# A change to a kernel

A Trainium2 kernel in raw Bass. Each change is traced through the code before it is run; then its result is given, and at the end why.

## The inputs

The reference program's inputs, by name, type and shape:

~~~text
x: float32 [3125, 256]
src: int32 [100000]
dst: int32 [100000]
edge_attr_64: float32 [100000, 64]
edge_weight: float32 [100000]
L0_gnn_W1: float32 [256, 256]
L0_gnn_att_src1: float32 [4, 64]
L0_gnn_att_dst1: float32 [4, 64]
L0_gnn_b1: float32 [256]
L0_gnn_W2: float32 [256, 256]
L0_gnn_att_src2: float32 [4, 64]
L0_gnn_att_dst2: float32 [4, 64]
L0_gnn_b2: float32 [256]
L1_gnn_Wq: float32 [256, 256]
L1_gnn_bq: float32 [256]
L1_gnn_Wk: float32 [256, 256]
L1_gnn_bk: float32 [256]
L1_gnn_Wv: float32 [256, 256]
L1_gnn_bv: float32 [256]
L2_gnn_W: float32 [320, 256]
L2_gnn_b: float32 [256]
L2_gnn_gamma: float32 [256]
L2_gnn_beta: float32 [256]
L3_gnn_W: float32 [4, 256, 64]
L3_gnn_a_self: float32 [4, 64]
L3_gnn_a_neigh: float32 [4, 64]
L3_gnn_bias: float32 [4, 64]
~~~

## The kernel

This version passes the check below. Parts that the changes do not touch are left out, as marked.

~~~python
from contextlib import ExitStack
import concourse.bass as bass
from concourse import mybir
P = 128
ALU = mybir.AluOpType
ACT = mybir.ActivationFunctionType
F32 = mybir.dt.float32
BF16 = mybir.dt.bfloat16
I32 = mybir.dt.int32
U32 = mybir.dt.uint32
AX = mybir.AxisListType
ENG = mybir.EngineType
N, D, E, DE = 3125, 256, 100000, 64
# ... lines 14 to 16 left out
STEP = 16
# ... lines 18 to 22 left out
UC = -(-U // P)
# ... lines 24 to 26 left out
TAIL = -(-(-(-E // P) + NB - 1 - (TURNS - 1) * STEP) // QUAD)
# ... lines 28 to 30 left out
MASKW = 3 * P + 1
BUFS = 3
SOON = 3
LATER = T // HALF * (HALF - SOON)
# ... lines 35 to 40 stand in the diff
        self.sem, self.n = sem, 0
    def up(self, instruction, by=1):
        instruction.then_inc(self.sem, by)
        self.n += by
# ... lines 45 to 47 left out
def gnn_kernel(nc, x_in, src_in, dst_in, attr_in, ew_in, W1, as1, ad1, b1, W2, as2, ad2, b2, Wq, bq, Wk, bk, Wv, bv,
               L2W, L2b, L2g, L2be, L3W, L3as, L3an, L3b, out, upto=99, dumps=None):
    ctx = ExitStack()
    def sb(name, shape, dt=F32, c=ctx):
        return c.enter_context(nc.sbuf_tensor(name, shape, dt))
# ... lines 53 to 57 left out
    class Phase:
# ... lines 59 to 61 left out
        def sem(self, name):
            s = nc.alloc_semaphore(f"{name}_{taken[0]}")
            self.sems.append(s)
            return s
        def end(self):
            nc.clear_and_free_semaphores(self.sems)
            nc.all_engine_barrier()
    def keep_busy(eng, scratch, count):
        wide = scratch.shape[1] // P
        for _ in range(count):
            eng.matmul(scratch.rearrange("p (k n) -> p k n", n=P), ident16[:, :],
                       ident16[:, :].rearrange("p (k n) -> p k n", k=1).to_broadcast([P, wide, P]), start=True, stop=True)
    def copy(eng, to, of):
        return eng.tensor_scalar(to, of, 1.0, None, ALU.mult)
    def flat(ap):
        return ap.rearrange("(a b) -> a b", a=1)
    ident = sb("ident", [P, P])
# ... lines 79 to 113 left out
    def sort_by_source():
        BLOCKS = T // HALF
        with ExitStack() as c:
# ... lines 117 to 121 left out
            with ExitStack() as c1:
                lo_e = sb("lo_e", [P, T], BF16, c1)
                hi_e = sb("hi_e", [P, T], F32, c1)
                def setup():
# ... lines 126 to 130 left out
                    with ExitStack() as c:
# ... lines 132 to 142 left out
                        with nc.Block() as block:
# ... lines 144 to 181 left out
                            def _(eng):
                                eng.wait_ge(chain, 9)
                                for k in range(5 * UC):
# ... lines 185 to 189 left out
                                    of = raw["w"][:, ch, :] if pl == 2 else planes[:, pl, ch, :]
                                    transpose_block(eng, pt[:, k % 4, 0:TR], of).then_inc(turned, 1)
# ... lines 192 to 221 left out
                with ExitStack() as c2:
                    ohl = sb("cnt_lo", [P, 2, P, HALF], BF16, c2)
                    digits = sb("cnt_digits", [P, P, HALF], BF16, c2)
                    totals = sb("cnt_totals", [P, NB, BLOCKS], F32, c2)
# ... lines 226 to 231 left out
                    sums = ps("cnt_sums", [P, 2, 512], c2)
# ... lines 233 to 305 left out
            V = ["lot", "base", "pick0", "place0", "rest", "pick1", "place1", "pos", "now"]
            A = ["high", "keep1", "keep0", "recs"]
            M = ["rank0", "compare1", "rank1", "compare0"]
            lrow_in = [ph.sem(f"rnk_rows{h}") for h in range(2)]
            landed = [ph.sem(f"rnk_landed{h}") for h in range(2)]
            vec, act, mat, told, freed, made, packed, saved = (ph.sem(n) for n in (
# ... lines 312 to 496 left out
        done = 0
        def __init__(self, name, ph, c, count, turns=1):
# ... lines 499 to 521 left out
        od = order[o]
# ... lines 523 to 767 left out
    def renew(tag, kind, mats, w_ap, vecs=(), guard=0.0, b_aps=(), scores=None, gathered=None, stores=(), columns=None,
              addend=None, counted=None, scatter=0, pad=0):
        M = len(mats)
        H = 8 if kind == "dot_add" else 4
# ... lines 772 to 775 left out
        CW = F + 2 if gat else F + 1
        width = D + 8 if scores else D
        SETS = 3 if M == 1 else 2
        with ExitStack() as c:
            W = sb(f"rn_w_{tag}", [P, 2, M * width], F32, c)
# ... lines 781 to 783 left out
            R = sb(f"rn_r_{tag}", [P, max(1, len(vecs)), D], F32, c)
# ... lines 785 to 816 left out
            PIECE = 5
            full = N // P
            slot = lambda b, m: (b % SETS) * M + m
            with nc.Block() as block:
                @block.vector
                def _(eng):
                    st = Steps(vec)
                    def did(name, b, ins):
                        st.up(ins)
                        mark[name, b] = st.n
# ... lines 827 to 863 left out
                        did("both", b, eng.tensor_tensor(agg(b), agg(b), by_head(node_a[:, b, 0:D]), ALU.add))
# ... lines 865 to 906 left out
                    def out_of(b, m):
                        if m == 0:
                            eng.wait_ge(done, b + 1)
                        if counted == m:
                            to = per_head(mats[m][:, b, 0:D + 8], 8, D // 8)
# ... lines 912 to 1012 left out
                def _(eng):
                    moving.feed(eng, 0, 0)
                    if kind is None:
# ... lines 1016 to 1022 left out
                        eng.dma_start(x_sb[0:N - full * P, full, :], x_in[full * P:N, :]).then_inc(given[NB // PIECE - 1], 16)
                    for dst, src in w_ap:
                        eng.dma_start(dst(W), src).then_inc(wl, 16)
                    for j, b in enumerate(b_aps):
                        eng.dma_start(B[:, j, :], flat(b).to_broadcast([P, D])).then_inc(wl, 16)
                    for j, v in enumerate(vecs):
                        eng.dma_start(R[:, j, :], v.to_broadcast([P, D])).then_inc(wl, 16)
                    if addend is not None:
                        eng.dma_start(beta_in[:, :], addend.to_broadcast([P, D])).then_inc(wl, 16)
# ... lines 1032 to 1038 left out
                    for b in range(NB):
                        if scores:
                            eng.wait_ge(evac, b + 1)
                        else:
                            eng.wait_ge(vec, mark[f"out{M - 1}", b])
# ... lines 1044 to 1087 left out
                def _(eng):
# ... lines 1089 to 1096 left out
                    def project(b):
                        eng.wait_ge(relued, 2 * b + 2)
                        if b >= SETS:
                            if scores:
                                eng.wait_ge(evac, b - SETS + 1)
                            else:
                                eng.wait_ge(vec, mark[f"out{M - 1}", b - SETS])
# ... lines 1104 to 1116 left out
    def leave(tag, vec_, guard):
        H, F = 4, DE
        PIECE = 5
        full = N // P
        with ExitStack() as c:
# ... lines 1122 to 1126 left out
            with nc.Block() as block:
# ... lines 1128 to 1150 left out
                def _(eng):
                    eng.dma_start(B[:, :], vec_.to_broadcast([P, D])).then_inc(loaded, 16)
                    for b in range(0, NB, PIECE):
                        eng.wait_ge(vec, mark[b])
                        end = min(b + PIECE, full)
                        eng.dma_start(out[b * P:end * P, :].rearrange("(b p) d -> p b d", p=P), x_sb[:, b:end, :])\
                            .then_inc(written, 16)
                    eng.dma_start(out[full * P:N, :], x_sb[0:N - full * P, full, :]).then_inc(written, 16)
# ... lines 1159 to 1166 left out
    class Ops:
# ... lines 1168 to 1171 left out
        def at(self, name, turn):
            return (turn.n + self.lead) * len(self.names) + self.place[name]
        def skip(self, *names):
            for n in names:
                assert self.names[self.k] == n, (self.names[self.k], n)
                self.k = (self.k + 1) % len(self.names)
                self.behind += 1
        def did(self, name, instruction):
            assert self.names[self.k] == name, (self.names[self.k], name)
            instruction.then_inc(self.sem, 1 + self.behind)
            self.k, self.behind = (self.k + 1) % len(self.names), 0
        def settle(self, eng):
            eng.sem_inc(self.sem, self.behind)
            self.behind = 0
    def attend(tag, o, table, kind, scatter=0):
        od = order[o]
        H, F = 4, D // 4
        own_max = kind == "self"
        KX = 2 if own_max else 1
        C = 4 * KX
        CW = F + KX
        W = H * CW
        R = H * STEP
        EX = KX * P
        FIRST, BRK = (0, P) if own_max else (None, 0)
        WEIGHT = None if own_max else P + 1
# ... lines 1198 to 1220 stand in the diff
            parts = sb(f"at_parts_{tag}", [P, 3, C, STEP], F32, c)
            logits = sb(f"at_log_{tag}", [R, 3, P], F32, c)
            tops = sb(f"at_tops_{tag}", [R, P], F32, c)
            fwd = sb(f"at_fwd_{tag}", [R, P], F32, c)
# ... lines 1225 to 1236 stand in the diff
            hot = sb(f"at_hot_{tag}", [P, 2, QUAD, P], F32, c)
            rows = sb(f"at_rows_{tag}", [P, 2, QUAD, H, CW], F32, c)
            pause = sb(f"at_pause_{tag}", [P, 2, QUAD, 2 * P], F32, c)
            po = ps(f"at_po_{tag}", [P, 4, 512], c)
            pb_bank = ps(f"at_pb_{tag}", [P, 512], c)
            pb = pb_bank[:, 0:STEP * 3 * C].rearrange("p (u k c) -> p u k c", u=STEP, k=3)
            spare_b = pb_bank[:, 3 * P:4 * P]
            ta = ps(f"at_ta_{tag}", [P, 512], c)
            tt = ps(f"at_tt_{tag}", [P, 512], c)
            pe = ps(f"at_pe_{tag}", [P, KX * R + 2 * H], c)
# ... lines 1247 to 1255 stand in the diff
                "at_vector", "at_scalar", "at_tensor", "at_fed", "at_told", "at_cleared"))
            landed = [[ph.sem(f"at_landed{s}_{q}") for q in range(4)] for s in range(BUFS)]
            idx_in = [ph.sem(f"at_idx_in{s}") for s in range(BUFS)]
            nrel_in = [ph.sem(f"at_nrel_in{s}") for s in range(BUFS)]
# ... lines 1260 to 1266 stand in the diff
                step(Turn(0, 0), False, True, True)
                with eng.Fori(0, LAPS - 1) as i:
                    for k in range(1, BUFS + 1):
# ... lines 1270 to 1273 left out
            with nc.Block() as block:
                @block.sync
                def _(eng):
                    units_of = lambda t: bass.ds(t.n * STEP, STEP)
                    def feed_idx(t):
                        eng.dma_start(idx[:, t.slot, :], od["oth"][:, units_of(t)]).then_inc(idx_in[t.slot], 16)
                    def feed_nrel(t):
                        eng.dma_start(nrel[:, t.slot, :], od["nrel"][:, units_of(t)]).then_inc(nrel_in[t.slot], 16)
                    def feed_masks(t):
# ... lines 1283 to 1294 stand in the diff
                    for k in range(BUFS):
# ... lines 1296 to 1301 stand in the diff
                    for h in range(2):
                        eng.wait_ge(act, s.at(f"hot_r{h}", Turn(0, -1)))
                        feed_rows(Turn(0, 1), h)
                    def step(t, first):
                        if not first:
                            eng.wait_ge(vec, v.at("shrink", t.plus(-1)))
# ... lines 1308 to 1311 left out
                        eng.wait_ge(mat, m.at("scores", t))
# ... lines 1313 to 1328 left out
                def _(eng):
                    def gather(t, quads):
                        eng.wait_ge(idx_in[t.slot], t.lap * 16 + 16)
                        for q in range(quads):
                            eng.wait_ge(paused, t.n * STEP + (q * QUAD + QUAD))
                            eng.wait_ge(vec, v.at(f"rows{q}", t.plus(-2)))
                            eng.sem_inc(fed, 1)
                            for j in range(QUAD):
# ... lines 1337 to 1341 left out
                                eng.memset(pause[:, q % 2, j, :], 0.0).then_inc(paused, 1)
                    eng.sem_inc(paused, 2 * QUAD)
                    with eng.Fori(0, LAPS - 1) as i:
                        for k in range(BUFS):
                            gather(Turn(i, k), STEP // QUAD)
                    for k in range(BUFS):
                        gather(Turn(LAPS - 1, k), STEP // QUAD if k < BUFS - 1 else TAIL)
                    if moving:
                        moving.send(eng, 0, 0, range(scatter))
# ... lines 1351 to 1361 stand in the diff
                    def step(t, sums, scores, spreads, short=False):
                        a = t.plus(-1)
                        quads = TAIL if short and not scores else STEP // QUAD
                        brk = masks[:, t.slot, BRK:BRK + P]
                        brk_after = masks[:, t.slot, BRK + P:BRK:-1]
                        tops_in = tops[:, :] if own_max else logits[:, 1, :]
                        gs = []
                        def groups(first, count):
                            if sums:
                                gs.extend(nc.values_load_multi_w_load_instructions(
                                    od["gof"][0:1, bass.ds(a.n * STEP + first, count)], engines=[ENG.DVE], min_val=0, max_val=NB,
                                    skip_runtime_bounds_check_because="the table is clamped to NB on the chip")[1])
                        groups(0, 1)
                        def add(*us):
                            for u in us:
                                if not sums or u >= quads * QUAD:
                                    v.skip(f"add{u}")
                                    continue
                                eng.wait_ge(mat, m.at(f"mm{u}", t))
                                done("rescale" if u < 2 else f"add{u - 2}", t)
                                to = acc2[:, u % 2, bass.ds(gs[u], 1), 0:W]
                                v.did(f"add{u}", eng.tensor_tensor(to, to, po[:, u % 4:u % 4 + 1, 0:W], ALU.add))
                        def weigh_rows(q):
                            if not sums or q >= quads:
                                return v.skip(f"rows{q}")
                            us = slice(q * QUAD, (q + 1) * QUAD)
                            v.did(f"rows{q}", eng.tensor_tensor(
                                rows[:, q % 2, :, :, 0:F],
                                ring[:, a.slot * STEP + q * QUAD:a.slot * STEP + (q + 1) * QUAD, 0:D]
                                .rearrange("p u (h f) -> p u h f", h=H),
                                pe[:, 0:R].rearrange("p (h u) -> p h u", h=H)[:, :, us].rearrange("p h u -> p u h")
                                .rearrange("p u (h o) -> p u h o", o=1).to_broadcast([P, QUAD, H, F]), ALU.mult))
                        if sums:
                            done("factor", a)
                            to = acc2[:, :, bass.ds(gs[0], 1), 0:W].rearrange("p a o (h f) -> p (a o) h f", h=H)
                            v.did("rescale", eng.tensor_tensor(to, to, factor.rearrange("p (a h o) -> p a h o", a=1, o=1).to_broadcast([P, 2, H, CW]),
                                                               ALU.mult))
                            eng.wait_ge(act, s.at("alphas", a))
                        else:
                            v.skip("rescale")
                        weigh_rows(0)
                        groups(1, quads * QUAD - 1)
                        if scores:
                            eng.wait_ge(mat, m.at("scores", t))
                            eng.wait_ge(act, s.at("own", a))
                            v.did("y", eng.tensor_tensor(logits[:, 1, :], scores_in, logits[:, 0, :], ALU.add))
                            done("y", t)
# ... lines 1409 to 1415 stand in the diff
                                done("withself", t)
                            else:
# ... lines 1418 to 1467 stand in the diff
                            v.did("under", eng.tensor_tensor(
                                less[:, 0:EX].rearrange("r (k e) -> r k e", k=KX), logits[:, 1:1 + KX, :],
                                top[:, :].rearrange("r (o e) -> r o e", o=1).to_broadcast([R, KX, P]), ALU.subtract))
                            if own_max:
# ... lines 1472 to 1481 stand in the diff
                            v.did("factor", eng.tensor_scalar(
                                factor, pe[:, KX * R:KX * R + H],
                                od["notfirst"][:, bass.ds(t.n, 1)], None, ALU.max))
                        else:
                            v.skip("factor")
                        if not sums and not scores:
# ... lines 1488 to 1492 left out
                def _(eng):
                    def step(t, sums, scores, spreads, short=False):
                        a = t.plus(-1)
                        quads = TAIL if short and not scores else STEP // QUAD
                        def reduce(q):
                            for j in range(QUAD):
                                u = q * QUAD + j
                                if not sums or q >= quads:
                                    m.skip(f"mm{u}")
                                    continue
                                if j == 0:
                                    eng.wait_ge(vec, v.at(f"rows{q}", t))
                                    eng.wait_ge(act, s.at(f"ext{q}", t))
                                eng.wait_ge(vec, v.at(f"add{u - 4}", t) if u >= 4 else v.at(f"add{u + 12}", a))
# ... lines 1507 to 1518 stand in the diff
                            eng.wait_ge(act, s.at(f"hot_r{h}", t))
                            if scores and h == 0:
                                eng.wait_ge(act, s.at("parts", a))
                            for k in range(HALF):
                                u = h * HALF + k
                                mm = eng.matmul(pb[:, u, :, :].rearrange("p k c -> p (k c)"),
                                                hot_r[:, h, k * P:(k + 1) * P],
                                                b_tab[:, bass.ds(gs[u], 1), :, 0:C].rearrange("p o k c -> p (o k) c"),
                                                start=True, stop=True)
                            m.did(f"spread{h}", mm)
                        if scores:
                            eng.wait_ge(act, s.at("picked", a))
                            if sums:
                                eng.wait_ge(vec, v.at("y", a))
                            eng.sem_inc(told, 1)
                            m.did("scores", eng.transpose(scores_in, picked[:, :, :].rearrange("p h u -> p (h u)"), ident[:, :]))
                            keep_busy(eng, spare_b, 6)
# ... lines 1536 to 1557 stand in the diff
                                eng.transpose(pe[:, k * R:(k + 1) * R], expd[:, k * P:(k + 1) * P], ident[0:R, 0:R])
                            m.did("back_turned", eng.matmul(pe[:, KX * R:KX * R + H],
                                                            expd[:, EX:EX + 1].to_broadcast([R, P]), ident[0:R, 0:R:STEP],
# ... lines 1561 to 1566 stand in the diff
                                keep_busy(eng, spare, 8)
                            eng.wait_ge(act, s.at("parts", t))
                            for k in range(3):
                                mm = eng.matmul(joined[0:C * STEP, :], parts[:, k, :, :].rearrange("p c u -> p (c u)"),
                                                ident[:, :], start=(k == 0), stop=(k == 2))
                            m.did("joined", mm)
                        else:
                            m.skip("joined")
                    run(eng, step)
                @block.scalar
                def _(eng):
                    done = lambda name, t: eng.wait_ge(act, s.at(name, t))
                    def step(t, sums, scores, spreads, short=False):
                        a = t.plus(-1)
                        quads = TAIL if short and not scores else STEP // QUAD
                        def one_hot(q, of, free):
                            if q >= quads:
                                return s.skip(f"away{q}", f"hot{q}")
                            if free is not None:
                                eng.wait_ge(mat, free)
# ... lines 1587 to 1594 left out
                        def extras(q, free):
                            if q >= quads:
                                return s.skip(f"ext{q}")
                            eng.wait_ge(mat, free)
# ... lines 1599 to 1601 left out
                        def hot_rows(h):
# ... lines 1603 to 1605 left out
                            if scores:
                                eng.wait_ge(mat, m.at(f"spread{h}", a))
# ... lines 1608 to 1627 left out
                        if scores:
                            eng.wait_ge(vec, v.at("shrink", t))
                            s.did("exp", eng.activation(expd[:, :], less[:, :], ACT.Exp))
                            eng.wait_ge(mat, m.at("back_turned", t))
                            s.did("alphas", eng.activation(al[:, :, :, :].rearrange("p k h u -> p (k h u)"), pe[:, 0:KX * R],
                                                           ACT.Copy))
                            eng.wait_ge(nrel_in[t.slot], t.lap * 16 + 16)
# ... lines 1635 to 1637 left out
                        if spreads:
                            eng.wait_ge(mat, m.at("spread1", t))
# ... lines 1640 to 1642 left out
                            for q in range(TAIL if short else STEP // QUAD):
                                eng.wait_ge(landed[n.slot][q], n.lap * 64 + 64)
                            if scores:
                                eng.wait_ge(mat, m.at("scores", t))
# ... lines 1647 to 1649 left out
                            eng.wait_ge(mat, m.at("joined", t))
# ... lines 1651 to 1657 left out
    def attend_dot(tag, o, table, k_tab, scatter):
        od = order[o]
        H, F = 8, D // 8
        CW = F + 1
        W = H * CW
        R = H * STEP
        BUF = 2
        PAIRS = STEP // 2
        EVEN = TURNS // BUF - 1
        V = ["prod0", "prod1", "rows0", "dot0", "rows1", "factor", "rescale", "prod2", "prod3", "dot1", "add0", "add1", "add2", "add3",
# ... lines 1668 to 1673 left out
        M = ["keys2", "keys3", "mm0", "mm1", "mm2", "mm3", "keys4", "keys5", "mm4", "mm5", "keys6", "keys7", "mm6", "mm7",
             "scores", "trip1", "mm8", "mm9", "trip2", "mm10", "mm11", "trip3", "mm12", "mm13",
             "trip4", "mm14", "mm15", "next0", "next1", "back_turned"]
        with ExitStack() as c:
# ... lines 1678 to 1681 left out
            totf = sb(f"ad_totf_{tag}", [1, BUF, H, STEP], F32, c)
            totb = sb(f"ad_totb_{tag}", [1, BUF, H, STEP], F32, c)
            tot_last = sb(f"ad_totl_{tag}", [1, BUF], F32, c)
# ... lines 1685 to 1688 left out
            fwd = sb(f"ad_fwd_{tag}", [R, P], F32, c)
            full = sb(f"ad_full_{tag}", [R, P], F32, c)
            bwd = sb(f"ad_bwd_{tag}", [R, P], F32, c)
            top = sb(f"ad_max_{tag}", [R, P], F32, c)
            line_f = sb(f"ad_linef_{tag}", [1, H, STEP], F32, c)
            line_b = sb(f"ad_lineb_{tag}", [1, H, STEP], F32, c)
            run_f = sb(f"ad_runf_{tag}", [1, H, STEP], F32, c)
            run_b = sb(f"ad_runb_{tag}", [1, H, STEP], F32, c)
            less = sb(f"ad_less_{tag}", [R, P + 1], F32, c)
# ... lines 1698 to 1702 left out
            tt = ps(f"ad_tt_{tag}", [P, 512], c)
            pe = ps(f"ad_pe_{tag}", [P, 512], c)
            spare = pe[:, 2 * P:4 * P]
            factor = pe[:, R + H:R + 2 * H]
            logits = tt[:, 0:P]
            row1, row3 = tt[0:1, P:P + R], tt[0:1, 2 * P:2 * P + R]
            col2, col4 = tt[0:R, 2 * P + R:2 * P + R + 1], tt[0:R, 2 * P + R + 1:2 * P + R + 2]
            row1_h, row3_h = (r.rearrange("o (h u) -> o h u", h=H) for r in (row1, row3))
            line = lambda ap: ap.rearrange("o h u -> o (h u)")
            ph = Phase()
            vec, act, mat, wtd, fed, told = (
# ... lines 1714 to 1717 left out
            masks_in = [ph.sem(f"ad_masks_in{b}") for b in range(BUF)]
# ... lines 1719 to 1731 left out
            with nc.Block() as block:
                @block.sync
                def _(eng):
                    units_of = lambda t: bass.ds(t.n * STEP, STEP)
                    def feed_idx(t):
                        eng.dma_start(idx[:, t.slot, :], od["oth"][:, units_of(t)]).then_inc(idx_in[t.slot], 16)
                    def feed_nrel(t):
                        eng.dma_start(nrel[:, t.slot, :], od["nrel"][:, units_of(t)]).then_inc(nrel_in[t.slot], 16)
                    def feed_masks(t):
                        for h in range(H):
                            eng.dma_start(masks[h * STEP:(h + 1) * STEP, t.slot, :], od["masks"][units_of(t), P:2 * P + 1])\
                                .then_inc(masks_in[t.slot], 16)
                        for w, to in ((0, totf[:, t.slot, :, 1:STEP]), (1, totb[:, t.slot, :, 0:STEP - 1])):
                            eng.dma_start(to, od["totals"][w:w + 1, bass.ds(t.n * STEP + w, STEP - 1)]
                                          .rearrange("w (o u) -> w o u", o=1).to_broadcast([1, H, STEP - 1]))\
                                .then_inc(masks_in[t.slot], 16)
                        eng.dma_start(tot_last[:, t.slot:t.slot + 1], od["totals"][0:1, bass.ds(t.n * STEP + STEP - 1, 1)])\
                            .then_inc(masks_in[t.slot], 16)
# ... lines 1750 to 1784 left out
                def _(eng):
                    def weigh_rows(q, t):
                        if q == 2:
                            eng.wait_ge(act, s.at("alphas", t.plus(-1)))
                        u = t.plus(-1).slot * STEP + q * QUAD
                        to = ring[:, u:u + QUAD, D:D + W].rearrange("p u (h f) -> p u h f", h=H)
                        g.did(f"rows{q}", eng.tensor_tensor(
                            to, to, al[:, :, (q - 2) * QUAD:(q - 1) * QUAD].rearrange("p h u -> p u h")
                            .rearrange("p u (h o) -> p u h o", o=1).to_broadcast([P, QUAD, H, CW]), ALU.mult))
# ... lines 1794 to 1822 left out
                def _(eng):
# ... lines 1824 to 1830 left out
                    def step(t, sums, scores, spreads, short=False):
                        a = t.plus(-1)
                        scored = TAIL if short else STEP // QUAD
                        quads = TAIL if short and not scores else STEP // QUAD
                        brk = masks[:, t.slot, 0:P]
# ... lines 1836 to 1842 left out
                        def add(*us):
                            for u in us:
                                if not sums or u >= quads * QUAD:
                                    v.skip(f"add{u}")
                                    continue
                                eng.wait_ge(mat, m.at(f"mm{u}", t))
                                done("rescale" if u < 2 else f"add{u - 2}", t)
                                to = acc2[:, u % 2, bass.ds(gs[u], 1), 0:W]
                                v.did(f"add{u}", eng.tensor_tensor(to, to, po[:, u % 4:u % 4 + 1, 0:W], ALU.add))
                        def weigh_rows(q):
                            if not sums:
                                return v.skip(f"rows{q}")
                            us = slice(q * QUAD, (q + 1) * QUAD)
                            to = ring[:, a.slot * STEP + q * QUAD:a.slot * STEP + (q + 1) * QUAD, D:D + W]\
                                .rearrange("p u (h f) -> p u h f", h=H)
                            v.did(f"rows{q}", eng.tensor_tensor(
                                to, to, pe[:, 0:R].rearrange("p (h u) -> p h u", h=H)[:, :, us].rearrange("p h u -> p u h")
                                .rearrange("p u (h o) -> p u h o", o=1).to_broadcast([P, QUAD, H, CW]), ALU.mult))
# ... lines 1861 to 1890 left out
                            v.did("factor", eng.tensor_scalar(
                                factor, pe[:, R:R + H],
                                od["notfirst"][:, bass.ds(a.n, 1)], None, ALU.max))
                            done("factor", t)
                            to = acc2[:, :, bass.ds(gs[0], 1), 0:W].rearrange("p a o (h f) -> p (a o) h f", h=H)
                            v.did("rescale", eng.tensor_tensor(to, to, factor.rearrange("p (a h o) -> p a h o", a=1, o=1).to_broadcast([P, 2, H, CW]),
                                                               ALU.mult))
# ... lines 1898 to 1913 left out
                            v.did("fwd", eng.tensor_tensor_scan(fwd[:, :], brk, logits, -BIG, ALU.add, ALU.max))
# ... lines 1915 to 1921 left out
                            v.did("carried", eng.tensor_tensor_scan(line(run_f[:, :, :]), line(totf[:, t.slot, :, :]),
                                                                    line(line_f[:, :, :]), -BIG, ALU.add, ALU.max))
                            done("carried", t)
                            v.did("carry", eng.scalar_tensor_tensor(
                                out=line_f[:, :, 0], in0=run_f[:, :, STEP - 1], scalar=tot_last[:, t.slot:t.slot + 1],
                                in1=row1_h[:, :, STEP - 1], op0=ALU.add, op1=ALU.max))
# ... lines 1928 to 1932 left out
                            v.did("full", eng.tensor_tensor_scan(full[:, :], brk, logits, col2, ALU.add, ALU.max))
                            done("full", t)
                            v.did("bwd", eng.tensor_tensor_scan(bwd[:, ::-1], brk_after, full[:, ::-1], -BIG,
                                                                ALU.add, ALU.max))
# ... lines 1937 to 1943 left out
                            v.did("back", eng.tensor_tensor_scan(
                                line(run_b[:, :, :])[:, ::-1], line(totb[:, t.slot, :, :])[:, ::-1],
                                line(line_b[:, :, :])[:, ::-1], -BIG, ALU.add, ALU.max))
# ... lines 1947 to 1951 left out
                            v.did("top", eng.tensor_tensor_scan(top[:, ::-1], brk_after, full[:, ::-1], col4,
                                                                ALU.add, ALU.max))
                            done("top", t)
                            v.did("under", eng.tensor_tensor(less[:, 0:P], logits, top[:, :], ALU.subtract))
                            v.did("shrink", eng.tensor_scalar(less[:, P:P + 1], col2, top[:, 0:1], 0.0,
                                                              ALU.subtract, ALU.min))
# ... lines 1958 to 2001 left out
                        def reduce(*us):
                            for u in us:
                                if not sums or u >= quads * QUAD:
                                    m.skip(f"mm{u}")
                                    continue
                                q, j = divmod(u, QUAD)
                                if j == 0:
                                    if q < 2:
                                        eng.wait_ge(vec, v.at(f"rows{q}", t))
                                    else:
                                        eng.wait_ge(wtd, g.at(f"rows{q}", t))
                                    eng.wait_ge(act, s.at(f"hot{q}", t if q else a))
                                eng.wait_ge(vec, v.at(f"add{u - 4}", t) if u >= 4 else v.at(f"add{u + 12}", a))
                                m.did(f"mm{u}", eng.matmul(po[:, u % 4, 0:W], hot[:, q % 2, j, :],
                                                           ring[:, a.slot * STEP + u, D:D + W],
                                                           start=True, stop=True))
                        def trip(k, after, out, of, size):
                            if not scores:
                                return m.skip(f"trip{k}")
                            eng.wait_ge(vec, v.at(after, t))
                            eng.sem_inc(told, 1)
                            m.did(f"trip{k}", eng.transpose(out, of, ident[0:size, 0:size]))
# ... lines 2024 to 2121 left out
        od = order[o]
        ph = Phase()
# ... lines 2124 to 2133 left out
        def add(q):
            for j in range(QUAD):
                wait_mm(q * QUAD + j)
                eng.wait_ge(vec, i * per + (per + last[j % 2]))
                g = bass.ds(gs[q * QUAD + j], 1)
                to = sums[j % 2][:, g, 0:width]
                own(eng.tensor_tensor(to, to, out_ps(q, j), ALU.add), False)
                last[j % 2] = n[0]
        return add
    def aggregate_edges(tag, o, table, we_ap):
        od = order[o]
# ... lines 2145 to 2311 left out
                    def reduce(i, q):
                        eng.wait_ge(msgs, i * 4 + q + 1)
                        for j in range(QUAD):
                            mm = eng.matmul(po[:, (q % 2) * 2 + j // 2, (j % 2) * D:(j % 2 + 1) * D], hot[:, q % 2, j, :],
                                            msg[:, q % 2, j, :], start=True, stop=True)
                            if j % 2:
                                mm.then_inc(summed, 1)
# ... lines 2319 to 2399 left out
~~~

## The check

Each version is built for the chip and then run in the instruction-level simulator with its race detector on. The run must end, and the outputs must be finite and agree with the reference within bounds. A version can fail by a data race, a semaphore race, a deadlock, NaN or inf, wrong values, a read of memory that it has not written, or a refusal by the build. The simulator fills memory that was never written with NaN and refuses most reads of bytes that still belong to an earlier tile.

## Change 1, to the kernel above

~~~diff
--- before.py
+++ after.py
@@ -35,6 +35,7 @@
 LAPS = TURNS // BUFS
 BIG = 1e30
 LN_EPS = 1e-5
+SQUARE = 32
 assert TAIL == 2 and T % UC == 0 and TR <= P and E % P == 32 and TURNS == LAPS * BUFS
 class Steps:
     def __init__(self, sem):
@@ -1198,23 +1199,21 @@
         mask0 = 0 if own_max else P
         MW = 2 * P + 1
         scored = ["y", "leaky", "withself" if own_max else "weigh", "fwd"]
-        under = ["end", "top", "under"] + (["firsts"] if own_max else []) + ["shrink"]
-        V = (["rescale", "rows0"] + scored + ["rows1", "add0", "add1", "add2", "add3", "col1", "carried", "carry",
-             "add4", "add5", "add6", "add7", "rows2", "begin", "full", "bwd", "rows3",
-             "add8", "add9", "add10", "add11", "col2", "back"] + under
-             + ["add12", "add13", "add14", "add15", "factor"])
+        under = ["top", "under"] + (["firsts"] if own_max else []) + ["shrink"]
+        V = (["rescale", "rows0"] + scored + ["turn1", "carried", "turn2", "full", "bwd", "turn3", "back", "turn4", "carry"] + under
+             + ["rows1", "add0", "add1", "add2", "add3", "rows2", "add4", "add5", "add6", "add7", "rows3",
+                "add8", "add9", "add10", "add11", "add12", "add13", "add14", "add15", "factor"])
         A = (["ext0", "away1", "hot1", "ext1", "away2", "hot2", "ext2", "far_r0", "hot_r0", "away3", "hot3", "ext3", "far_r1", "hot_r1", "exp", "alphas",
               "away0", "hot0", "parts", "picked", "own"] + (["selfs"] if own_max else []))
-        M = ["scores", "mm0", "mm1", "mm2", "mm3", "trip1", "mm4", "mm5", "mm6", "mm7", "trip2", "mm8", "mm9", "mm10", "mm11",
-             "trip3", "spread0", "trip4", "mm12", "mm13", "mm14", "mm15", "back_turned", "spread1", "joined"]
+        M = ["scores", "mm0", "mm1", "mm2", "mm3", "mm4", "mm5", "mm6", "mm7", "mm8", "mm9", "mm10", "mm11",
+             "spread0", "back_turned", "mm12", "mm13", "mm14", "mm15", "spread1", "joined"]
         with ExitStack() as c:
             ring = sb(f"at_ring_{tag}", [P, BUFS * STEP, TABW], F32, c)
             idx = sb(f"at_idx_{tag}", [P, BUFS, STEP], U32, c)
             nrel = sb(f"at_nrel_{tag}", [P, BUFS, STEP], F32, c)
             masks = sb(f"at_masks_{tag}", [R, BUFS, MW], F32, c)
-            totf = sb(f"at_totf_{tag}", [1, BUFS, H, STEP], F32, c)
-            totb = sb(f"at_totb_{tag}", [1, BUFS, H, STEP], F32, c)
-            tot_last = sb(f"at_totl_{tag}", [1, BUFS], F32, c)
+            totf = sb(f"at_totf_{tag}", [R, BUFS, 2, STEP + 1], F32, c)
+            totb = sb(f"at_totb_{tag}", [R, BUFS, 2, STEP + 1], F32, c)
             rows_r = sb(f"at_rr_{tag}", [P, 2, HALF * P], BF16, c)
             hot_r = sb(f"at_hr_{tag}", [P, 2, HALF * P], BF16, c)
             picked = sb(f"at_picked_{tag}", [P, H, STEP], F32, c)
@@ -1225,12 +1224,12 @@
             full = sb(f"at_full_{tag}", [R, P], F32, c)
             bwd = sb(f"at_bwd_{tag}", [R, P], F32, c)
             top = sb(f"at_max_{tag}", [R, P], F32, c)
-            begin = sb(f"at_begin_{tag}", [R, 1], F32, c)
-            end = sb(f"at_end_{tag}", [R, 1], F32, c)
-            line_f = sb(f"at_linef_{tag}", [1, H, STEP], F32, c)
-            line_b = sb(f"at_lineb_{tag}", [1, H, STEP], F32, c)
-            run_f = sb(f"at_runf_{tag}", [1, H, STEP], F32, c)
-            run_b = sb(f"at_runb_{tag}", [1, H, STEP], F32, c)
+            begin = sb(f"at_begin_{tag}", [R, SQUARE], F32, c)
+            end = sb(f"at_end_{tag}", [R, SQUARE], F32, c)
+            line_f = sb(f"at_linef_{tag}", [R, 2, STEP + 1], F32, c)
+            line_b = sb(f"at_lineb_{tag}", [R, 2, STEP + 1], F32, c)
+            run_f = sb(f"at_runf_{tag}", [R, 2, STEP + 1], F32, c)
+            run_b = sb(f"at_runb_{tag}", [R, 2, STEP + 1], F32, c)
             less = sb(f"at_less_{tag}", [R, EX + 1], F32, c)
             expd = sb(f"at_exp_{tag}", [R, EX + 1], F32, c)
             al = sb(f"at_al_{tag}", [P, KX, H, STEP], F32, c)
@@ -1247,9 +1246,6 @@
             factor = pe[:, KX * R + H:KX * R + 2 * H]
             joined = tt[:, 0:P]
             scores_in, spare = ta[0:R, 0:P], ta[:, P:4 * P]
-            row1, row3 = tt[0:1, P:P + R], tt[0:1, 2 * P:2 * P + R]
-            col2, col4 = tt[0:R, P + R:P + R + 1], tt[0:R, 2 * P + R:2 * P + R + 1]
-            row1_h, row3_h = (r.rearrange("o (h u) -> o h u", h=H) for r in (row1, row3))
             line = lambda ap: ap.rearrange("o h u -> o (h u)")
             ph = Phase()
             vec, act, mat, fed, told, cleared = (ph.sem(n) for n in (
@@ -1260,7 +1256,7 @@
             masks_in = [ph.sem(f"at_masks_in{s}") for s in range(BUFS)]
             rows_in = [ph.sem(f"at_rows_in{h}") for h in range(2)]
             v, s, m = Ops(vec, V, 3), Ops(act, A, 1), Ops(mat, M, 1)
-            paused = ph.sem("at_paused")
+            paused, blank = ph.sem("at_paused"), ph.sem("at_blank")
             moving = Scatter(f"at_{tag}", ph, c, scatter) if scatter else None
             def run(eng, step):
                 step(Turn(0, -1), False, False, True)
@@ -1283,12 +1279,10 @@
                         for h in range(H):
                             eng.dma_start(masks[h * STEP:(h + 1) * STEP, t.slot, :], od["masks"][units_of(t), mask0:mask0 + MW])\
                                 .then_inc(masks_in[t.slot], 16)
-                        for w, to in ((0, totf[:, t.slot, :, 1:STEP]), (1, totb[:, t.slot, :, 0:STEP - 1])):
-                            eng.dma_start(to, od["totals"][w:w + 1, bass.ds(t.n * STEP + w, STEP - 1)]
-                                          .rearrange("w (o u) -> w o u", o=1).to_broadcast([1, H, STEP - 1]))\
+                        for w, to in ((0, totf[0:R:SQUARE, t.slot, :, 1:STEP + 1]), (1, totb[0:R:SQUARE, t.slot, :, 0:STEP])):
+                            eng.dma_start(to, od["totals"][w:w + 1, units_of(t)]
+                                          .rearrange("w (o u) -> w o u", o=1).to_broadcast([R // SQUARE, 2, STEP]))\
                                 .then_inc(masks_in[t.slot], 16)
-                        eng.dma_start(tot_last[:, t.slot:t.slot + 1], od["totals"][0:1, bass.ds(t.n * STEP + STEP - 1, 1)])\
-                            .then_inc(masks_in[t.slot], 16)
                     def feed_rows(t, h):
                         eng.dma_start(rows_r[:, h, :], od["relrow"][bass.ds(t.n * STEP + h * HALF, HALF), :]
                                       .rearrange("(o t) e -> o (t e)", o=1).to_broadcast([P, HALF * P])).then_inc(rows_in[h], 16)
@@ -1296,6 +1290,7 @@
                         feed_idx(Turn(0, k))
                     for h in range(2):
                         feed_rows(Turn(0, 0), h)
+                    eng.wait_ge(blank, 2)
                     feed_masks(Turn(0, 0))
                     feed_nrel(Turn(0, 0))
                     feed_masks(Turn(0, 1))
@@ -1351,11 +1346,11 @@
                 @block.vector
                 def _(eng):
                     done = lambda name, t: eng.wait_ge(vec, v.at(name, t))
-                    eng.memset(totf[:, :, :, 0:1], -BIG).then_inc(vec, 1)
-                    eng.memset(totb[:, :, :, STEP - 1:STEP], -BIG).then_inc(vec, 1)
+                    eng.memset(totf[:, :, :, :], -BIG).then_inc(blank, 1)
+                    eng.memset(totb[:, :, :, :], -BIG).then_inc(blank, 1)
                     eng.memset(line_f[:, :, 0:1], -BIG).then_inc(vec, 1)
-                    eng.memset(line_b[:, :, STEP - 1:STEP], -BIG).then_inc(vec, 1)
-                    eng.sem_inc(vec, 2 * len(V) - 4)
+                    eng.memset(line_b[:, :, STEP:STEP + 1], -BIG).then_inc(vec, 1)
+                    eng.sem_inc(vec, 2 * len(V) - 2)
                     for lane in range(2):
                         eng.memset(acc2[:, lane, :, :], 0.0).then_inc(cleared, 1)
                     eng.wait_ge(cleared, 2)
@@ -1409,7 +1404,7 @@
                             v.did("leaky", eng.scalar_tensor_tensor(out=logits[:, 1, :], in0=logits[:, 1, :], scalar=0.2,
                                                                     in1=logits[:, 1, :], op0=ALU.mult, op1=ALU.max))
                             done("leaky", t)
-                            eng.wait_ge(masks_in[t.slot], t.lap * (16 * (H + 3)) + 16 * (H + 3))
+                            eng.wait_ge(masks_in[t.slot], t.lap * (16 * (H + 2)) + 16 * (H + 2))
                             if own_max:
                                 eng.wait_ge(act, s.at("selfs", a))
                                 v.did("withself", eng.tensor_tensor(tops[:, :], logits[:, 1, :], logits[:, 2, :], ALU.max))
@@ -1418,50 +1413,29 @@
                                 v.did("weigh", eng.tensor_tensor(logits[:, 1, :], logits[:, 1, :],
                                                                  masks[:, t.slot, WEIGHT:WEIGHT + P], ALU.mult))
                                 done("weigh", t)
-                            v.did("fwd", eng.tensor_tensor_scan(fwd[:, :], brk, tops_in, -BIG, ALU.add, ALU.max))
-                        else:
-                            v.skip(*scored)
-                        weigh_rows(1)
-                        add(0, 1, 2, 3)
-                        if scores:
-                            eng.wait_ge(mat, m.at("trip1", t))
-                            v.did("col1", copy(eng, line_f[:, :, 1:STEP], row1_h[:, :, 0:STEP - 1]))
-                            done("col1", t)
+                            v.did("fwd", eng.tensor_tensor_scan(fwd[:, ::-1], brk, tops_in, -BIG, ALU.add, ALU.max))
+                            done("fwd", t)
+                            v.did("turn1", eng.transpose(line_f[:, :, 1:STEP + 1], fwd[:, 0:SQUARE].rearrange("r (h u) -> r h u", h=2)))
+                            done("turn1", t)
                             v.did("carried", eng.tensor_tensor_scan(line(run_f[:, :, :]), line(totf[:, t.slot, :, :]),
                                                                     line(line_f[:, :, :]), -BIG, ALU.add, ALU.max))
                             done("carried", t)
-                            v.did("carry", eng.scalar_tensor_tensor(
-                                out=line_f[:, :, 0], in0=run_f[:, :, STEP - 1], scalar=tot_last[:, t.slot:t.slot + 1],
-                                in1=row1_h[:, :, STEP - 1], op0=ALU.add, op1=ALU.max))
-                        else:
-                            v.skip("col1", "carried", "carry")
-                        add(4, 5, 6, 7)
-                        weigh_rows(2)
-                        if scores:
-                            eng.wait_ge(mat, m.at("trip2", t))
-                            v.did("begin", copy(eng, begin[:, :], col2))
-                            done("begin", t)
+                            v.did("turn2", eng.transpose(begin[:, :].rearrange("r (h u) -> r h u", h=2), run_f[:, :, 0:STEP]))
+                            done("turn2", t)
                             v.did("full", eng.tensor_tensor_scan(full[:, :], brk, tops_in, begin[:, 0:1], ALU.add, ALU.max))
                             done("full", t)
                             v.did("bwd", eng.tensor_tensor_scan(bwd[:, ::-1], brk_after, full[:, ::-1], -BIG,
                                                                 ALU.add, ALU.max))
-                        else:
-                            v.skip("begin", "full", "bwd")
-                        weigh_rows(3)
-                        add(8, 9, 10, 11)
-                        if scores:
-                            eng.wait_ge(mat, m.at("trip3", t))
-                            v.did("col2", copy(eng, line_b[:, :, 0:STEP - 1], row3_h[:, :, 1:STEP]))
-                            done("col2", t)
+                            done("bwd", t)
+                            v.did("turn3", eng.transpose(line_b[:, :, 0:STEP], bwd[:, 0:SQUARE].rearrange("r (h u) -> r h u", h=2)))
+                            done("turn3", t)
                             v.did("back", eng.tensor_tensor_scan(
                                 line(run_b[:, :, :])[:, ::-1], line(totb[:, t.slot, :, :])[:, ::-1],
                                 line(line_b[:, :, :])[:, ::-1], -BIG, ALU.add, ALU.max))
-                        else:
-                            v.skip("col2", "back")
-                        if scores:
-                            eng.wait_ge(mat, m.at("trip4", t))
-                            v.did("end", copy(eng, end[:, :], col4))
-                            done("end", t)
+                            done("back", t)
+                            v.did("turn4", eng.transpose(end[:, :].rearrange("r (h u) -> r h u", h=2), run_b[:, :, 1:STEP + 1]))
+                            v.did("carry", copy(eng, line_f[:, :, 0:1], run_f[:, :, STEP:STEP + 1]))
+                            done("turn4", t)
                             v.did("top", eng.tensor_tensor_scan(top[:, ::-1], brk_after, full[:, ::-1], end[:, 0:1],
                                                                 ALU.add, ALU.max))
                             done("top", t)
@@ -1472,10 +1446,16 @@
                                 done("under", t)
                                 v.did("firsts", eng.tensor_tensor(less[:, P:2 * P], less[:, P:2 * P],
                                                                   masks[:, t.slot, FIRST:FIRST + P], ALU.add))
-                            v.did("shrink", eng.tensor_scalar(less[:, EX:EX + 1], begin[:, :], top[:, 0:1], 0.0,
+                            v.did("shrink", eng.tensor_scalar(less[:, EX:EX + 1], begin[:, 0:1], top[:, 0:1], 0.0,
                                                               ALU.subtract, ALU.min))
                         else:
-                            v.skip(*under)
+                            v.skip(*scored, "turn1", "carried", "turn2", "full", "bwd", "turn3", "back", "turn4", "carry", *under)
+                        weigh_rows(1)
+                        add(0, 1, 2, 3)
+                        weigh_rows(2)
+                        add(4, 5, 6, 7)
+                        weigh_rows(3)
+                        add(8, 9, 10, 11)
                         add(12, 13, 14, 15)
                         if scores:
                             eng.wait_ge(act, s.at("alphas", t))
@@ -1507,12 +1487,6 @@
                                 m.did(f"mm{u}", eng.matmul(po[:, u % 4, 0:W], hot[:, q % 2, j, :],
                                                            rows[:, q % 2, j, :, :].rearrange("p h f -> p (h f)"),
                                                            start=True, stop=True))
-                        def trip(k, after, out, of, size):
-                            if not scores:
-                                return m.skip(f"trip{k}")
-                            eng.wait_ge(vec, v.at(after, t))
-                            eng.sem_inc(told, 1)
-                            m.did(f"trip{k}", eng.transpose(out, of, ident[0:size, 0:size]))
                         def spread(h, gs):
                             if not spreads:
                                 return m.skip(f"spread{h}")
@@ -1536,22 +1510,17 @@
                         else:
                             m.skip("scores")
                         reduce(0)
-                        trip(1, "fwd", row1, fwd[:, P - 1:P], R)
                         reduce(1)
-                        trip(2, "carry", col2, line(run_f[:, :, :]), 1)
-                        if scores:
-                            keep_busy(eng, spare, 8)
                         reduce(2)
-                        trip(3, "bwd", row3, bwd[:, 0:1], R)
                         gs = None
                         if spreads:
                             _, gs = nc.values_load_multi_w_load_instructions(
                                 od["gof"][0:1, bass.ds((t.n + 1) * STEP, STEP)], engines=[ENG.PE], min_val=0, max_val=NB,
                                 skip_runtime_bounds_check_because="the table is clamped to NB on the chip")
                         spread(0, gs)
-                        trip(4, "back", col4, line(run_b[:, :, :]), 1)
-                        reduce(3)
                         if scores:
+                            if sums:
+                                eng.wait_ge(vec, v.at(f"rows{quads - 1}", t))
                             eng.wait_ge(act, s.at("exp", t))
                             eng.sem_inc(told, 1)
                             for k in range(KX):
@@ -1561,6 +1530,7 @@
                                                             start=True, stop=True))
                         else:
                             m.skip("back_turned")
+                        reduce(3)
                         spread(1, gs)
                         if spreads:
                             if scores:
~~~

### Trace

1. Hunks in order.
- `SQUARE = 32` is added.
- `V`, `M` lists: trips, `col1`, `begin`, `col2`, `end` go. `turn1`..`turn4` come, rows1..add15 move behind `shrink`, and `back_turned` moves before mm12.
- `totf`/`totb` become [R, BUFS, 2, 17] and `tot_last` goes. `begin`/`end` become [R, 32], and the line and run buffers [R, 2, 17].
- The PSUM views `row1`, `row3`, `col2`, `col4` in `tt` go. A semaphore `blank` comes.
- `feed_masks`: H+2 DMAs instead of H+3, with a partition step of 32. Sync waits `blank` for 2.
- Vector set-up: four memsets, with `sem_inc(vec, 2 * len(V) - 2)`.
- Vector step: the four PE trips become VectorE transposes, and `fwd` is written reversed.
- Tensor step: `trip`, its waits and one `keep_busy` are removed, and a wait on `rows{quads - 1}` is added before `back_turned`.

2. Lists against code. The vector issues rescale, rows0, y, leaky, withself or weigh, fwd, turn1, carried, turn2, full, bwd, turn3, back, turn4, carry, top, under, (firsts), shrink, rows1, add0-3, rows2, add4-7, rows3, add8-15, factor. `V` lists exactly that, and the `else` skip names the same run. The tensor engine issues scores, mm0-11, spread0, back_turned, mm12-15, spread1, joined. `M` agrees, so no assertion in `Ops.did` or `skip` fires.

3. Start value of `vec`. The lead is 3, so `Turn(0,-1)` starts at 2·len(V). Two memsets add 2 and `sem_inc` adds 2·len(V)−2, a match. The other two memsets now go to `blank`, which is why the constant went from 4 to 2. `done("turn1", t)` before `carried` needs the full total, so column 0 of `line_f` has been set by then; `line_b` likewise.

4. Does the totals DMA race the wider memset? The memsets now cover the bytes the DMA writes. `eng.memset(totf[:, :, :, :], -BIG).then_inc(blank, 1)` and its twin raise `blank` to 2. Sync runs `eng.wait_ge(blank, 2)` before the first `feed_masks`, for every slot. The memsets wait on nothing, so sync cannot hang there. Later refills follow the wait on `shrink` of the previous turn, and `shrink` comes after `back`, the last reader of the totals.

5. DMA count: H mask copies + 2 = 6, 96 per lap. The vector waits `t.lap * (16 * (H + 2)) + 16 * (H + 2)`, the full value. The destination `totf[0:R:SQUARE, t.slot, :, 1:STEP + 1]` has shape [2, 2, 16] (R = 64), and the source is broadcast to [2, 2, 16]. The partition step sits in dim 0, which is where the Trainium skill's DMA page says a DMA takes its partitions from. Later dims stay within a row.

6. Transposes. The Trainium skill's VectorE page gives this engine independent 32×32 block transposes, SBUF to SBUF. `fwd[:, 0:32]` is 64 rows, two blocks. Block b holds heads 2b and 2b+1, 16 units each. Output row 32b receives column 0 of its 32 rows. `fwd[:, ::-1]` puts the last scan value in column 0. So `line_f[32b, h, 1+u]` is unit u's final maximum, as intended. Input and output both have shape [64, 2, 16]. Whether the builder takes the 3-D form is not on the printed lines; nothing printed forbids it.

7. Forward carry. Position 0: totf −BIG, line_f the carry, so run_f[0] = carry. Position u+1: max(run_f[u] + totals0[u], unit u). `turn2` sends run_f[0..15] back to column 0 of `begin`: unit 0 gets the carry, unit 15 gets run_f[15]. The new carry is run_f[16] = max(run_f[15] + totals0[15], unit 15), the old `carry` formula. At head 1 the −BIG in position 0 cuts off head 0.

8. Backward. Old: run_b[u] = max(run_b[u+1] + totals1[u+1], bwd of u+1), end[u] = run_b[u]. New: run_b[u] = max(run_b[u+1] + totals1[u], bwd of u), with run_b[16] = −BIG, and end[u] = run_b[u+1]. For u = 15 that is −BIG, and for u = 14 it is max(−BIG + totals1[15], bwd 15): equal to the old one. totals1[16n] is newly read and feeds only run_b[0], which `turn4` does not take. The scan state does pass through it into the next head, where −BIG suppresses it if finite. The writer of `totals` is left out.

9. Are the unused rows 1-31 and 33-63 ever unwritten or infinite? The memset writes totf and totb on all R rows. The transpose fills all 32 rows of each block from scanned columns. `carry` copies all rows. Each scan takes the max with a finite line value, and two −1e30 sum to −2e30, far from the fp32 limit. No NaN arises.

10. Vector chain hazards. Each consumer has its wait: `done("fwd")`, `turn1`, `carried`, `turn2`, `full`, `bwd`, `turn3`, `back`, `turn4`. `carry` reads `run_f`, which was ordered by `done("carried", t)`. Its write of line_f column 0 is read next turn, after `done("turn1", t)`, whose count lies beyond it. `less` is rewritten after the wait on `own` of a, which follows `exp` and `alphas` of a.

11. The removed trips carried vector waits on the tensor queue. Does `back_turned` overwrite `pe` while rows are still being weighed? It now stands before mm12, yet `eng.wait_ge(vec, v.at(f"rows{quads - 1}", t))` is rows3 when scores hold, the last reader of `pe[:, 0:R]`. `rescale` and the earlier `factor` come before that. `alphas` of a precedes `exp` of t on ScalarE, and that is waited for. VectorE's next access to the `pe` bank is `factor`, after `alphas` of t. No bank conflict.

12. Other banks. `ta`: scores waits for y of a; the remaining `keep_busy(eng, spare, 8)` follows exp of t, hence y of t. `tt` now holds only `joined`. `rows` halves: rows2 follows add0-3, which waited for mm0-3, and rows3 follows mm4-7. rows0 and rows1 follow the previous turn's add15.

13. Deadlock, middle turn: scores → y..shrink → rows1 → add0-3 → mm4-7 → add4-7 → rows3 → back_turned → alphas, with rows2 behind add0-3, and mm8-11 behind rows2 and add4-7. back_turned needs exp, which stands behind ext3 and hot_r1 on ScalarE. With rows in two halves those should need only mm7 and spread1 of a; the call arguments are left out. mm12 needs add8, which needs mm8. No cycle.

14. Turn 0, sums false: rows1-3 and add0-15 are skipped and credited at `factor`, which waits for alphas of 0. Gather of turn 2 waits for those credits, and nothing in turn 0 needs gather 2. On the tensor engine mm0-11 are credited only at spread0, which waits for hot_r0. A ScalarE `ext` waiting there on mm3 would close a cycle. In `Turn(0,-1)` the old order had that same credit point before spread0 with the trips skipped, so the ext calls must be gated when there are no sums. That leaves gating by `sums` or by `scores`; `extras` needs the alphas of a, which do not exist in turn 0. Gate left out.

15. Last step: scores and spreads false, quads = TAIL = 2. mm0-7 run, and `back_turned` is skipped without a wait. `told` loses four increments per turn; no printed line waits on it.

16. Forecast: no printed line shows a fault. The riskiest new access is the totals DMA over bytes the memset writes, closed by `eng.wait_ge(blank, 2)`; next is `back_turned` over `pe`, closed by the wait on rows3. What remains is the builder's view of the transposes and the left-out ScalarE gate. The version should pass.

Verdict before the run: it passes the check (chance of passing: 82 in 100).

### Result

The version passed the check. It also gave the right result on a Trainium2 chip.

## Why change 1 passed

A near version failed with a data race:

~~~text
PsumBankConflict: PSUM bank conflict (core 0): DVE READ(at_ta_0a) and the earlier PE WRITE(at_ta_0a) both use PSUM bank 5, partitions 0-31, and nothing orders them: the earlier instruction is PE instruction #2944 and engine DVE is only synchronized with PE instructions through #2930.
Prior Instruction I-5685 :  PE Matmult out=[dt.float32@at_ta_0a_set+128:[[512, 128], [1, 384]]] in=[dt.bfloat16@ident16_set:[[128, 128], [0, 3], [1, 128]], dt.bfloat16@ident16_set:[[128, 128], [1, 128]]] start_tensor_calc=True stop_tensor_calc=True tile_size=(128, 128) tile_position=(0, 0) 
[cut]
~~~

From that version to this one:

~~~diff
--- before.py
+++ after.py
@@ -1512,6 +1512,4 @@
                         reduce(0)
                         reduce(1)
-                        if scores:
-                            keep_busy(eng, spare, 8)
                         reduce(2)
                         gs = None
~~~

The weakest place is PSUM bank `ta`. `scores_in` is `ta[0:R, 0:P]` and `spare` is `ta[:, P:4 * P]`, so filler matmuls into `spare` share a bank with the vector's `y`, which reads `scores_in`.

The old filler stood behind `trip(2, "carry", ...)`, whose vector wait came after `y`. Change 1 removes the trips, and the filler between `reduce(1)` and `reduce(2)` with them.

The near version kept that filler. With sums, `reduce(1)` still waits for `rows1`, now behind `shrink`. In `step(Turn(0, 0), False, True, True)` sums are false, both reduces only skip, and no vector wait separates `scores` from the filler.

The message fits. Its write has columns 128 to 511, which is `spare`. Likely #2930 is the `scores` transpose, then six `spare_b` matmuls, then eight into `spare`, the last being #2944; the reader is likely `y`.

The filler that stays, before `joined`, follows `back_turned`, which under scores runs `eng.wait_ge(act, s.at("exp", t))`; `exp` follows `shrink`, hence `y`. The deciding rule is a skill page's: a TensorE write and a VectorE read must not meet in one bank and quadrant, disjoint columns included. The near version on a chip: not run.

The trace in hindsight. The forecast was right. Step 12 decided it: the remaining `keep_busy(eng, spare, 8)` follows `exp` of t, hence `y` of t. Step 1 listed the filler's removal, but no step asked what leaving it would do in the turn without sums.

Steps 4 (which feeds follow the `shrink` wait), 13 and 14 (the ScalarE calls and their gate) rested partly on left-out lines. The pass settles, for build and simulator, the three-dimensional transpose form and the feared `ext` cycle; the chip result confirms the outputs there.

To carry over. When cross-engine round trips are removed, list the waits that went with them and check each filler matmul in a bank that another engine reads, above all in the first turn, where skipped work drops its waits too.
